# Partition-major host layout for the second and third bottom weights and the third and fourth top weights, with matching load DMAs

A Trainium2 kernel in raw Bass, reviewed for correctness before it was run.

## The reference

~~~python
import numpy as np
import jax
import jax.numpy as jnp
def _softmax(x, axis=-1):
    return jax.nn.softmax(x, axis=axis)
def _gelu(x):
    return jax.nn.gelu(x, approximate=True)
def _silu(x):
    return jax.nn.silu(x)
def _sigmoid(x):
    return jax.nn.sigmoid(x)
def _layernorm(x, axis=-1, eps=1e-05):
    m = jnp.mean(x, axis=axis, keepdims=True)
    v = jnp.var(x, axis=axis, keepdims=True)
    return (x - m) / jnp.sqrt(v + eps)
def _scatter_add(tgt, idx, src, axis=0):
    return tgt.at[idx].add(src)
def _segment_sum(src, seg, n):
    return jax.ops.segment_sum(src, seg, n)
kernel_name = 'mk_rec_standalone_d1_rec_r8_6c65bb'
def setup_inputs(seed: int=0):
    np.random.seed(seed)
    _w = jnp.asarray
    def _rec_inputs():
        import jax
        import jax.numpy as jnp
        _rk = jax.random.key(seed)
        r_dense_x = -0.00338568 + 1.0005 * jax.random.normal(jax.random.fold_in(_rk, 1), (512, 13), jnp.float32)
        r_cat_idx = jnp.stack([jax.random.randint(jax.random.fold_in(jax.random.fold_in(_rk, 2), 0), (512,), 2, 12500, jnp.int32), jax.random.randint(jax.random.fold_in(jax.random.fold_in(_rk, 2), 1), (512,), 1, 99999, jnp.int32), jax.random.randint(jax.random.fold_in(jax.random.fold_in(_rk, 2), 2), (512,), 0, 12500, jnp.int32), jax.random.randint(jax.random.fold_in(jax.random.fold_in(_rk, 2), 3), (512,), 5, 12500, jnp.int32), jax.random.randint(jax.random.fold_in(jax.random.fold_in(_rk, 2), 4), (512,), 20, 99993, jnp.int32), jax.random.randint(jax.random.fold_in(jax.random.fold_in(_rk, 2), 5), (512,), 0, 99993, jnp.int32), jax.random.randint(jax.random.fold_in(jax.random.fold_in(_rk, 2), 6), (512,), 2, 99999, jnp.int32), jax.random.randint(jax.random.fold_in(jax.random.fold_in(_rk, 2), 7), (512,), 2, 99995, jnp.int32), jax.random.randint(jax.random.fold_in(jax.random.fold_in(_rk, 2), 8), (512,), 0, 99999, jnp.int32), jax.random.randint(jax.random.fold_in(jax.random.fold_in(_rk, 2), 9), (512,), 2, 99986, jnp.int32), jax.random.randint(jax.random.fold_in(jax.random.fold_in(_rk, 2), 10), (512,), 4, 99999, jnp.int32), jax.random.randint(jax.random.fold_in(jax.random.fold_in(_rk, 2), 11), (512,), 15, 99999, jnp.int32), jax.random.randint(jax.random.fold_in(jax.random.fold_in(_rk, 2), 12), (512,), 0, 99989, jnp.int32), jax.random.randint(jax.random.fold_in(jax.random.fold_in(_rk, 2), 13), (512,), 5, 99990, jnp.int32), jax.random.randint(jax.random.fold_in(jax.random.fold_in(_rk, 2), 14), (512,), 2, 99996, jnp.int32), jax.random.randint(jax.random.fold_in(jax.random.fold_in(_rk, 2), 15), (512,), 3, 99994, jnp.int32), jax.random.randint(jax.random.fold_in(jax.random.fold_in(_rk, 2), 16), (512,), 0, 99998, jnp.int32), jax.random.randint(jax.random.fold_in(jax.random.fold_in(_rk, 2), 17), (512,), 13, 99998, jnp.int32), jax.random.randint(jax.random.fold_in(jax.random.fold_in(_rk, 2), 18), (512,), 10, 12498, jnp.int32), jax.random.randint(jax.random.fold_in(jax.random.fold_in(_rk, 2), 19), (512,), 0, 99999, jnp.int32), jax.random.randint(jax.random.fold_in(jax.random.fold_in(_rk, 2), 20), (512,), 0, 99995, jnp.int32), jax.random.randint(jax.random.fold_in(jax.random.fold_in(_rk, 2), 21), (512,), 1, 99998, jnp.int32), jax.random.randint(jax.random.fold_in(jax.random.fold_in(_rk, 2), 22), (512,), 1, 99997, jnp.int32), jax.random.randint(jax.random.fold_in(jax.random.fold_in(_rk, 2), 23), (512,), 2, 99989, jnp.int32), jax.random.randint(jax.random.fold_in(jax.random.fold_in(_rk, 2), 24), (512,), 6, 12500, jnp.int32), jax.random.randint(jax.random.fold_in(jax.random.fold_in(_rk, 2), 25), (512,), 2, 99995, jnp.int32)], axis=1)
        return (r_dense_x, r_cat_idx)
    r_dense_x, r_cat_idx = _rec_inputs()
    def _L0_rec_setup():
        import jax, jax.numpy as jnp
        import numpy as np
        N_CAT, N_CONT, E, VOCAB = (26, 13, 128, 12500)
        B = 2048
        DENSE_DIMS = [512, 256]
        TOP_DIMS = [1024, 1024, 512, 256]
        N_PAIRS = (N_CAT + 1) * N_CAT // 2
        TOP_IN = N_PAIRS + E
        def _dense_params(key, dims):
            Ws, bs, ks = ([], [], jax.random.split(key, len(dims) - 1))
            for i, k in enumerate(ks):
                fan_in, fan_out = (dims[i], dims[i + 1])
                Ws.append(jax.random.normal(k, (fan_in, fan_out), jnp.float32) / np.sqrt(fan_in).astype(np.float32))
                bs.append(jnp.zeros((fan_out,), jnp.float32))
            return (Ws, bs)
        key = jax.random.key(seed)
        k_x, k_i, k_e, k_b, k_t = jax.random.split(key, 5)
        dense_x = jax.random.normal(k_x, (B, N_CONT), jnp.float32)
        cat_idx = jax.random.randint(k_i, (B, N_CAT), 0, VOCAB, jnp.int64)
        emb_table = jax.random.normal(k_e, (N_CAT, VOCAB, E), jnp.float32) * 0.01
        (Wd1, Wd2, Wdf), (bd1, bd2, bdf) = _dense_params(k_b, [N_CONT] + DENSE_DIMS + [E])
        (Wt1, Wt2, Wt3, Wt4, Wo), (bt1, bt2, bt3, bt4, bo) = _dense_params(k_t, [TOP_IN] + TOP_DIMS + [1])
        return dict(dense_x=dense_x, cat_idx=cat_idx, emb_table=emb_table, Wd1=Wd1, bd1=bd1, Wd2=Wd2, bd2=bd2, Wdf=Wdf, bdf=bdf, Wt1=Wt1, bt1=bt1, Wt2=Wt2, bt2=bt2, Wt3=Wt3, bt3=bt3, Wt4=Wt4, bt4=bt4, Wo=Wo, bo=bo)
    _L0_rec_all = _L0_rec_setup()
    _L0_rec_in = {k: v for k, v in _L0_rec_all.items() if k in ('emb_table', 'Wd1', 'bd1', 'Wd2', 'bd2', 'Wdf', 'bdf', 'Wt1', 'bt1', 'Wt2', 'bt2', 'Wt3', 'bt3', 'Wt4', 'bt4', 'Wo', 'bo')}
    del _L0_rec_all
    return {'r_dense_x': r_dense_x, 'r_cat_idx': r_cat_idx, 'L0_rec_emb_table': _L0_rec_in['emb_table'], 'L0_rec_Wd1': _L0_rec_in['Wd1'], 'L0_rec_bd1': _L0_rec_in['bd1'], 'L0_rec_Wd2': _L0_rec_in['Wd2'], 'L0_rec_bd2': _L0_rec_in['bd2'], 'L0_rec_Wdf': _L0_rec_in['Wdf'], 'L0_rec_bdf': _L0_rec_in['bdf'], 'L0_rec_Wt1': _L0_rec_in['Wt1'], 'L0_rec_bt1': _L0_rec_in['bt1'], 'L0_rec_Wt2': _L0_rec_in['Wt2'], 'L0_rec_bt2': _L0_rec_in['bt2'], 'L0_rec_Wt3': _L0_rec_in['Wt3'], 'L0_rec_bt3': _L0_rec_in['bt3'], 'L0_rec_Wt4': _L0_rec_in['Wt4'], 'L0_rec_bt4': _L0_rec_in['bt4'], 'L0_rec_Wo': _L0_rec_in['Wo'], 'L0_rec_bo': _L0_rec_in['bo']}
def reference(r_dense_x, r_cat_idx, L0_rec_emb_table, L0_rec_Wd1, L0_rec_bd1, L0_rec_Wd2, L0_rec_bd2, L0_rec_Wdf, L0_rec_bdf, L0_rec_Wt1, L0_rec_bt1, L0_rec_Wt2, L0_rec_bt2, L0_rec_Wt3, L0_rec_bt3, L0_rec_Wt4, L0_rec_bt4, L0_rec_Wo, L0_rec_bo):
    import jax
    import jax.numpy as jnp
    def _L0_rec_ref(dense_x, cat_idx, emb_table, Wd1, bd1, Wd2, bd2, Wdf, bdf, Wt1, bt1, Wt2, bt2, Wt3, bt3, Wt4, bt4, Wo, bo):
        import jax, jax.numpy as jnp
        import numpy as np
        N_CAT, N_CONT, E, VOCAB = (26, 13, 128, 12500)
        B = 2048
        DENSE_DIMS = [512, 256]
        TOP_DIMS = [1024, 1024, 512, 256]
        N_PAIRS = (N_CAT + 1) * N_CAT // 2
        TOP_IN = N_PAIRS + E
        def _dense_params(key, dims):
            Ws, bs, ks = ([], [], jax.random.split(key, len(dims) - 1))
            for i, k in enumerate(ks):
                fan_in, fan_out = (dims[i], dims[i + 1])
                Ws.append(jax.random.normal(k, (fan_in, fan_out), jnp.float32) / np.sqrt(fan_in).astype(np.float32))
                bs.append(jnp.zeros((fan_out,), jnp.float32))
            return (Ws, bs)
        fm = emb_table[jnp.arange(N_CAT)[None, :], cat_idx]
        h = jax.nn.relu(dense_x @ Wd1 + bd1)
        h = jax.nn.relu(h @ Wd2 + bd2)
        dense = jax.nn.relu(h @ Wdf + bdf)
        Z = jnp.concatenate([fm, dense[:, None, :]], axis=1)
        S = jnp.einsum('bie,bje->bij', Z, Z)
        iu, ju = np.triu_indices(N_CAT + 1, k=1)
        interactions = S[:, iu, ju]
        x = jnp.concatenate([interactions, dense], axis=-1)
        x = jax.nn.relu(x @ Wt1 + bt1)
        x = jax.nn.relu(x @ Wt2 + bt2)
        x = jax.nn.relu(x @ Wt3 + bt3)
        x = jax.nn.relu(x @ Wt4 + bt4)
        return jax.nn.sigmoid(x @ Wo + bo)
    y = _L0_rec_ref(r_dense_x, r_cat_idx, L0_rec_emb_table, L0_rec_Wd1, L0_rec_bd1, L0_rec_Wd2, L0_rec_bd2, L0_rec_Wdf, L0_rec_bdf, L0_rec_Wt1, L0_rec_bt1, L0_rec_Wt2, L0_rec_bt2, L0_rec_Wt3, L0_rec_bt3, L0_rec_Wt4, L0_rec_bt4, L0_rec_Wo, L0_rec_bo)
    return y
_drawn_inputs = setup_inputs
def setup_inputs(seed=0):
    import zlib
    import numpy as np
    out = dict(_drawn_inputs(seed))
    spreads = {'L0_rec_bd1': (0.0, 0.8),
     'L0_rec_bd2': (0.0, 0.8),
     'L0_rec_bdf': (0.0, 0.8),
     'L0_rec_bt1': (0.0, 0.731),
     'L0_rec_bt2': (0.0, 0.285),
     'L0_rec_bt3': (0.0, 0.524),
     'L0_rec_bt4': (0.0, 0.8)}
    factors = {'r_dense_x': 4.758,
     'L0_rec_emb_table': 8.0,
     'L0_rec_Wd1': 5.207,
     'L0_rec_Wd2': 5.439,
     'L0_rec_Wdf': 3.865,
     'L0_rec_Wt1': 4.142,
     'L0_rec_Wt2': 2.74,
     'L0_rec_Wt3': 4.233,
     'L0_rec_Wt4': 3.12,
     'L0_rec_Wo': 4.006}
    for name, (base, spread) in spreads.items():
        noise = np.random.default_rng([zlib.crc32(name.encode()), seed]).standard_normal(out[name].shape)
        drawn = base * np.exp(spread * noise) if base else spread * noise
        out[name] = jnp.asarray(drawn.astype(out[name].dtype))
    for name, factor in factors.items():
        out[name] = (out[name] * factor).astype(out[name].dtype)
    return out
~~~

## The kernel before

This version passed the check below.

~~~python
import concourse.bass as bass
from concourse import mybir
from contextlib import ExitStack
F32 = mybir.dt.float32
F32R = mybir.dt.float32r
I32 = mybir.dt.int32
U32 = mybir.dt.uint32
ALU = mybir.AluOpType
ACT = mybir.ActivationFunctionType
P = 128
N_CAT, N_CONT, E, VOCAB = 26, 13, 128, 12500
BATCH = 512
TILES = BATCH // P
BOT = [N_CONT, 512, 256, E]
NZ = N_CAT + 1
HALF = NZ // 2
PAIRS = NZ * HALF
PAIR_CHUNKS = 3
IC = NZ // PAIR_CHUNKS
PC = IC * HALF
TOP = [PAIRS + E, 1024, 1024, 512, 256]
M1, M2, M3 = (n // P for n in TOP[1:4])
HALF2 = TOP[2] // 2
Q = 4
GROUPS = P // Q
SQ = 32
SETS = 4
SET = P // SETS
BF = P // SET
SET_BLOCKS = 6
BLOCKS = N_CAT
SET_COLUMNS = TILES * SETS * SET_BLOCKS
GROUP_BLOCKS = [4, 3, 4, 2] * 2
NG = len(GROUP_BLOCKS)
GROUP_FROM = [sum(GROUP_BLOCKS[:g]) for g in range(NG)]
ACT_ZT, DVE_ZT = 8, 6
RING = 34
PRODUCTS_1, PRODUCTS_2, PRODUCTS_3 = 6 * PAIR_CHUNKS, 6 * M1, 3 * M2
FEATURES_1 = [{8: [0]}, {2: [0], 17: [1]}, {2: [0], 17: [1]}, {}]
FEATURES_2 = [{2: [1], 20: [2], 32: [3]}, {16: [2], 26: [3], 46: [4]}, {16: [2], 26: [3], 46: [4]}, {}]
FEATURES_3 = [{2: [4], 16: [5]}, {10: [5]}, {10: [5]}, {}]
GRAMS_2 = [{8: 0, 38: 1}, {4: 0, 32: 1}, {4: 0, 32: 1}, {}]
GRAMS_3 = [{22: 2}, {16: 2}, {16: 2}, {}]
FIRST_COLUMNS = 2 * SET_BLOCKS
TURN_1, TURN_1B = PRODUCTS_1 - 5, 4
TURN_2 = PRODUCTS_2 // 2 + 6
TURN_2B = 6
TURNS = 5
SPLITS = [("w2", 0), ("w2", 1), ("w2", 2), ("w1", 0), ("w1", 1), ("w1", 2)] + [("w2", k) for k in range(3, M1)] + [("w3", k) for k in range(0, M2, 2)]
MID_SPLITS = PAIR_CHUNKS + M1
SPLITS_1 = 1 + SPLITS.index(("w1", 2))
COLS = {}
_at = 0
for _name, _n in (("bd1", 4), ("bd2", 2), ("bdf", 1), ("bo", 1)):
    COLS[_name] = _at
    _at += _n
N_SMALL = _at
ROW2, ROW3, ROW4, ROWO = 0, TOP[2], TOP[2] + TOP[3], TOP[2] + TOP[3] + TOP[4]
N_ROWS = ROWO + TOP[4]
ROW1 = N_ROWS
def block_column(t, i):
    u, i = divmod(BLOCKS * t + i, BLOCKS // 2)
    if i == SET_BLOCKS:
        return SET_COLUMNS + u
    return 2 * SET_BLOCKS * u + (i if i < SET_BLOCKS else i - 1)
def group_of(i):
    return max(g for g in range(NG) if GROUP_FROM[g] <= i)
def at_least(engine, sem, n):
    if n > 0:
        engine.wait_ge(sem, n)
def build(nc, x_t, cat_idx, emb, small, rows_in, wd1, wd2, wdf, wt1, wt2, wt3, wt4, out):
    ctx = ExitStack()
    with ctx:
        def sb(name, shape, dt=F32, where=ctx):
            return where.enter_context(nc.sbuf_tensor(name, shape, dt))
        def pb(name, shape, dt=F32):
            return ctx.enter_context(nc.psum_tensor(name, shape, dt))
        def sem(name):
            return ctx.enter_context(nc.semaphore(name))
        w1h = sb("w1h", [P, PAIR_CHUNKS, TOP[1]], F32R)
        w2h = sb("w2h", [P, M1, TOP[2]], F32R)
        w3h = sb("w3h", [P, M2, TOP[3]], F32R)
        with ExitStack() as whole:
            w1 = sb("w1", [P, PAIR_CHUNKS, TOP[1]], where=whole)
            w2 = sb("w2", [P, M1, TOP[2]], where=whole)
            w3 = sb("w3", [P, M2, TOP[3]], where=whole)
        w1l = sb("w1l", [P, PAIR_CHUNKS, TOP[1]], F32R)
        w2l = sb("w2l", [P, M1, TOP[2]], F32R)
        w3l = sb("w3l", [P, M2, TOP[3]], F32R)
        w4 = sb("w4", [P, M3, TOP[4]])
        sm = sb("sm", [P, N_SMALL])
        bc = sb("bc", [P, N_ROWS])
        rows = sb("rows", [P, RING, E])
        zt = sb("zt", [P, GROUPS // 2, Q, 32])
        xb = sb("xb", [P, NZ + HALF, SQ])
        xp = sb("xp", [P, NZ, HALF])
        raw = sb("raw", [P, 2, HALF2])
        xth = sb("xth", [P, PAIR_CHUNKS, P], F32R)
        xtl = sb("xtl", [P, PAIR_CHUNKS, P], F32R)
        dense_t = sb("dense_t", [P, BATCH])
        pre = sb("pre", [P, TILES, TOP[1]])
        ident = sb("ident", [P, P])
        row_of = sb("row_of", [P, TILES * BLOCKS], I32)
        a3 = sb("a3", [P, M3, P])
        z4 = sb("z4", [P, 2, TOP[4]])
        logits = sb("logits", [P, P])
        probs = sb("probs", [TILES, P])
        table_warm = sb("table_warm", [P, 1])
        with ExitStack() as start:
            w1d = sb("w1d", [P, TOP[1]], where=start)
            bt1 = sb("bt1", [P, TOP[1]], where=start)
            xc = sb("xc", [N_CONT, BATCH], where=start)
            wd2_sb = sb("wd2_sb", [P, 4, BOT[2]], where=start)
            wdf_sb = sb("wdf_sb", [P, 2, BOT[3]], where=start)
            idx = sb("idx", [P, TILES * BLOCKS], I32, where=start)
            idx_clip = sb("idx_clip", [P, TILES * BLOCKS], I32, where=start)
            idx_neg = sb("idx_neg", [P, TILES * BLOCKS], I32, where=start)
            base = sb("base", [P, TILES * BLOCKS], I32, where=start)
            step = sb("step", [P, SET_COLUMNS], I32, where=start)
            quarter = sb("quarter", [P, 1], where=start)
        a1h = sb("a1h", [P, M1, P], F32R)
        a1l = sb("a1l", [P, M1, P], F32R)
        a2h = sb("a2h", [P, M2, P], F32R)
        a2l = sb("a2l", [P, M2, P], F32R)
        wd1_sb = a3[:].rearrange("p a b -> p (a b)")[0:N_CONT, :]
        flat_pre = pre[:].rearrange("p t n -> p (t n)")
        h1 = flat_pre[:, 0:4 * BATCH].rearrange("p (m b) -> p m b", m=4)
        h2 = flat_pre[:, 4 * BATCH:6 * BATCH].rearrange("p (m b) -> p m b", m=2)
        tp = pb("tp", [P, 2, 512])
        gp = pb("gp", [P, 4, 512])
        mp = pb("mp", [P, 2, 512])
        idx_in = sem("idx_in")
        bottom_in = sem("bottom_in")
        small_in = sem("small_in")
        wd2_in = sem("wd2_in")
        w1d_in = sem("w1d_in")
        bt1_in = sem("bt1_in")
        w4_in = sem("w4_in")
        rows_sem = sem("rows_sem")
        w_mid = sem("w_mid")
        w_in = [sem(f"w_in{n}") for n in range(len(SPLITS))]
        step_made = sem("step_made")
        base_made = sem("base_made")
        ident_made = sem("ident_made")
        zeroed = sem("zeroed")
        idx_step = sem("idx_step")
        gathered = [[sem(f"gathered{p}_{g}") for g in range(NG)] for p in range(2)]
        bot_ready = sem("bot_ready")
        bot_out = sem("bot_out")
        pre_ready = sem("pre_ready")
        pre_out = sem("pre_out")
        w_hi = sem("w_hi")
        w_lo = sem("w_lo")
        ft_ready = sem("ft_ready")
        zt_act = sem("zt_act")
        zt_dve = sem("zt_dve")
        gram_ready = sem("gram_ready")
        xb_ready = sem("xb_ready")
        xp_act = sem("xp_act")
        xp_dve = sem("xp_dve")
        pairs_ready = sem("pairs_ready")
        xt_hi = sem("xt_hi")
        xt_lo = sem("xt_lo")
        l1_ready = sem("l1_ready")
        a1_hi = sem("a1_hi")
        a1_lo = sem("a1_lo")
        l2_ready = sem("l2_ready")
        a2_hi = sem("a2_hi")
        a2_lo = sem("a2_lo")
        l3_ready = sem("l3_ready")
        raw_ready = sem("raw_ready")
        turned = sem("turned")
        a3_ready = sem("a3_ready")
        l4_ready = sem("l4_ready")
        z4_ready = sem("z4_ready")
        logits_ready = sem("logits_ready")
        logits_turned = sem("logits_turned")
        probs_ready = sem("probs_ready")
        out_done = sem("out_done")
        def bias(name, m):
            return sm[:, COLS[name] + m:COLS[name] + m + 1]
        def grams_by_column(n):
            return gp[:, 0:2, :].rearrange("p k (g j) -> p j (k g)", j=SQ)[:, 0:n, :]
        def pairs_of(i0, n):
            flat = xb[:].rearrange("p a b -> p (a b)")
            return bass.AP(tensor=flat.tensor, offset=flat.offset + (SQ + 1) * i0 + SQ, ap=[list(flat.ap[0]), [SQ + 1, n], [SQ, HALF]])
        def zt_features(j, f0, f1):
            return zt[:].rearrange("p g q f -> p (g q) f")[:, SET * (j % 2):SET * (j % 2 + 1), f0:f1]
        def transposed(g, n0, nf):
            return gp[:, 2 + g % 2, n0 * SET:(n0 + nf) * SET].rearrange("p (f r) -> p r f", f=nf)
        def split_weights(n):
            name, k = SPLITS[n]
            if name == "w1":
                return [w[0:PC, k, :] for w in (w1, w1h, w1l)]
            if name == "w2":
                return [w[:, k, :] for w in (w2, w2h, w2l)]
            return [w[:, k:k + 2, :].rearrange("p k n -> p (k n)") for w in (w3, w3h, w3l)]
        def split_bank(n):
            rows_of = PC if SPLITS[n][0] == "w1" else P
            return tp[:].rearrange("p k n -> p (k n)")[0:rows_of, :]
        block = ctx.enter_context(nc.Block())
        @block.sync
        def _(sp):
            sp.dma_start(idx[:], cat_idx).then_inc(idx_in, 16)
            sp.dma_start(wd1_sb[:], wd1).then_inc(bottom_in, 16)
            sp.dma_start(xc[:], x_t).then_inc(bottom_in, 16)
            sp.dma_start(sm[:], small).then_inc(small_in, 16)
            sp.dma_start(wd2_sb[:], wd2.rearrange("(k p) n -> p k n", p=P)).then_inc(wd2_in, 16)
            sp.wait_ge(idx_step, 4)
            sp.dma_start(wdf_sb[:], wdf.rearrange("(k p) n -> p k n", p=P)).then_inc(wd2_in, 16)
            def load_to_split(n):
                name, k = SPLITS[n]
                dst = split_weights(n)[0]
                if name == "w1":
                    src = wt1[k * PC:(k + 1) * PC, :]
                elif name == "w2":
                    src = wt2[k * P:(k + 1) * P, :]
                else:
                    src = wt3[k * P:(k + 2) * P, :].rearrange("(k p) n -> p k n", p=P)
                    dst = dst.rearrange("p (k n) -> p k n", k=2)
                sp.dma_start(dst, src).then_inc(w_in[n], 16)
            load_to_split(0)
            sp.dma_start(w1d[:], wt1[PAIRS:PAIRS + E, :]).then_inc(w1d_in, 16)
            load_to_split(1)
            sp.dma_start(bt1[:], bass.AP(tensor=rows_in.tensor, offset=rows_in.offset + ROW1, ap=[[0, P], [1, TOP[1]]])).then_inc(bt1_in, 16)
            for n in range(2, MID_SPLITS):
                sp.wait_ge(w_in[n - 2], 16)
                load_to_split(n)
            sp.wait_ge(gathered[0][NG - 1], 16 * GROUP_BLOCKS[NG - 1])
            sp.dma_start(bc[:], bass.AP(tensor=rows_in.tensor, offset=rows_in.offset, ap=[[0, P], [1, N_ROWS]])).then_inc(rows_sem, 16)
            for n in range(MID_SPLITS, len(SPLITS)):
                if n == MID_SPLITS + 1:
                    sp.wait_ge(rows_sem, 16)
                elif n > MID_SPLITS + 1:
                    sp.wait_ge(w_in[n - 2], 16)
                load_to_split(n)
            sp.wait_ge(w_in[len(SPLITS) - 1], 16)
            sp.dma_start(w4[:], wt4.rearrange("(k p) n -> p k n", p=P)).then_inc(w4_in, 16)
            sp.wait_ge(probs_ready, 1)
            sp.dma_start(out.rearrange("(t p) c -> t (p c)", p=P), probs[:]).then_inc(out_done, 16)
            sp.wait_ge(out_done, 16)
        @block.gpsimd
        def _(pool):
            pool.iota(step[:], pattern=[[0, SETS * TILES], [VOCAB, SET_BLOCKS]], base=0, channel_multiplier=0).then_inc(step_made, 1)
            pool.memset(ident[:], 0.0).then_inc(ident_made, 1)
            pool.wait_ge(ident_made, 1)
            pool.affine_select(out=ident[:], in_=ident[:], compare_op=ALU.not_equal, fill=1.0, base=0,
                               pattern=[[-1, P]], channel_multiplier=1).then_inc(ident_made, 1)
            pool.wait_ge(idx_step, 4)
            for t in range(TILES):
                for i in range(BLOCKS):
                    n = BLOCKS * t + i
                    if n >= RING:
                        before, was = divmod(n - RING, BLOCKS)
                        pool.wait_ge(ft_ready, NG * before + group_of(was) + 1)
                    if t == 0 and i == SET_BLOCKS:
                        pool.wait_ge(idx_step, 8)
                    c = block_column(t, i)
                    pool.indirect_dma_start(
                        out=rows[:, n % RING, :], out_offset=None, in_=emb.rearrange("c v e -> (c v) e"),
                        in_offset=bass.IndirectOffsetOnAxis(ap=row_of[:, c:c + 1].bitcast(U32), axis=0),
                    ).then_inc(gathered[t % 2][group_of(i)], 16)
        @block.tensor
        def _(pe):
            def bottom():
                pe.wait_ge(bottom_in, 32)
                n = 0
                for m in range(4):
                    at_least(pe, bot_out, n - 1)
                    pe.matmul(mp[:, n % 2, :], wd1_sb[:, m * P:(m + 1) * P], xc[:], start=True, stop=True).then_inc(bot_ready, 1)
                    n += 1
                pe.wait_ge(wd2_in, 32)
                for m in range(2):
                    at_least(pe, bot_out, n - 1)
                    for k in range(4):
                        if m == 0:
                            pe.wait_ge(bot_out, k + 1)
                        last = pe.matmul(mp[:, n % 2, :], wd2_sb[:, k, m * P:(m + 1) * P], h1[:, k, :], start=(k == 0), stop=(k == 3))
                    last.then_inc(bot_ready, 1)
                    n += 1
                for k in range(2):
                    pe.wait_ge(bot_out, 4 + k + 1)
                    last = pe.matmul(mp[:, n % 2, :], wdf_sb[:, k, :], h2[:, k, :], start=(k == 0), stop=(k == 1))
                last.then_inc(bot_ready, 1)
            def dense_products(n):
                t, h = divmod(n, 2)
                if n == 0:
                    pe.wait_ge(bot_out, 7)
                elif n >= 2:
                    pe.wait_ge(pre_out, n - 1)
                pe.matmul(mp[:, (n + 1) % 2, :], dense_t[:, t * P:(t + 1) * P], w1d[:, h * 512:(h + 1) * 512], start=True, stop=True).then_inc(pre_ready, 1)
            def transpose_features(t, g):
                i0, nb = GROUP_FROM[g], GROUP_BLOCKS[g]
                pe.wait_ge(gathered[t % 2][g], 16 * nb * (t // 2 + 1))
                if g == 2:
                    pe.wait_ge(zt_act, ACT_ZT * t + 1)
                elif g == 3:
                    pe.wait_ge(zt_dve, DVE_ZT * t + 2)
                elif g == 4:
                    pe.wait_ge(zt_act, ACT_ZT * t + 3)
                elif g == 5:
                    pe.wait_ge(zt_dve, DVE_ZT * t + 3)
                elif g == 6:
                    pe.wait_ge(zt_act, ACT_ZT * t + 5)
                elif g == 7:
                    pe.wait_ge(zt_dve, DVE_ZT * t + 5)
                for n in range(nb):
                    last = pe.transpose(gp[:, 2 + g % 2, n * P:(n + 1) * P], rows[:, (BLOCKS * t + i0 + n) % RING, :], ident[:])
                last.then_inc(ft_ready, 1)
            def grams(t, j):
                pe.wait_ge(zt_act, ACT_ZT * t + 2 * (j + 1))
                pe.wait_ge(zt_dve, DVE_ZT * t + (1, 3, 4, 6)[j])
                for g in range(GROUPS // SETS * j, GROUPS // SETS * (j + 1)):
                    for q in range(Q):
                        c = SQ * (g % 16)
                        last = pe.matmul(gp[SQ * q:SQ * (q + 1), g // 16, c:c + NZ], zt[:, g % 16, q, :], zt[:, g % 16, q, 0:NZ], start=True, stop=True)
                last.then_inc(gram_ready, 1)
            def transpose_pairs(t):
                for c in range(PAIR_CHUNKS):
                    if c == 0:
                        pe.wait_ge(xp_act, t + 1)
                        pe.wait_ge(xb_ready, 2 * (t + 1))
                    if c == 1:
                        pe.wait_ge(xp_dve, t + 1)
                    src = xp[:, IC * c:IC * (c + 1), :].rearrange("p i d -> p (i d)")
                    last = pe.transpose(gp[0:PC, 1, c * P:(c + 1) * P], src, ident[:])
                last.then_inc(pairs_ready, 1)
            def layer_1(t):
                for n in range(PRODUCTS_1):
                    for g in FEATURES_1[t].get(n, ()):
                        transpose_features(t + 1, g)
                    if n == 0:
                        if t == 0:
                            pe.wait_ge(w_lo, SPLITS_1)
                            pe.wait_ge(pre_out, 2 * TILES)
                        pe.wait_ge(xt_hi, t + 1)
                    if n == 2 * PAIR_CHUNKS:
                        pe.wait_ge(xt_lo, t + 1)
                    if n == PRODUCTS_1 // 2:
                        at_least(pe, z4_ready, t)
                    if n == TURN_1:
                        if t == 0:
                            pe.wait_ge(w_lo, MID_SPLITS)
                        turn(t, 0)
                    h, r = divmod(n, PRODUCTS_1 // 2)
                    c, part = (r // 2, r % 2) if r < 2 * PAIR_CHUNKS else (r - 2 * PAIR_CHUNKS, 2)
                    a, w = ((xth, w1h), (xth, w1l), (xtl, w1h))[part]
                    last = pe.matmul(mp[:, h, :], a[0:PC, c, :], w[0:PC, c, h * 512:(h + 1) * 512], start=(r == 0), stop=(r == PRODUCTS_1 // 2 - 1))
                    if r == PRODUCTS_1 // 2 - 1:
                        last.then_inc(l1_ready, 1)
            def turn(t, i):
                pe.wait_ge(raw_ready, TURNS * t + i + 1)
                for c in range(4):
                    last = pe.transpose(tp[:, i % 2, c * P:(c + 1) * P], raw[:, i % 2, c * P:(c + 1) * P], ident[:])
                last.then_inc(turned, 1)
            def layer_2(t):
                for n in range(PRODUCTS_2):
                    for g in FEATURES_2[t].get(n, ()):
                        transpose_features(t + 1, g)
                    if n in GRAMS_2[t]:
                        grams(t + 1, GRAMS_2[t][n])
                    if n == TURN_1B:
                        turn(t, 1)
                    if n == TURN_2:
                        turn(t, 2)
                    h, k, part = n // (3 * M1), n % (3 * M1) // 3, n % 3
                    cols = slice(h * HALF2, (h + 1) * HALF2)
                    if h == 0 and k % 4 == 0 and part == 0:
                        pe.wait_ge(a1_hi, 2 * t + k // 4 + 1)
                    if h == 0 and k % 4 == 0 and part == 2:
                        pe.wait_ge(a1_lo, 2 * t + k // 4 + 1)
                    a, w = ((a1h, w2h), (a1h, w2l), (a1l, w2h))[part]
                    last = pe.matmul(mp[:, h, :], a[:, k, :], w[:, k, cols], start=(k == 0 and part == 0), stop=(k == M1 - 1 and part == 2))
                    if k == M1 - 1 and part == 2:
                        last.then_inc(l2_ready, 1)
            def layer_3(t):
                if t == 0:
                    pe.wait_ge(w_lo, len(SPLITS))
                for n in range(PRODUCTS_3):
                    for g in FEATURES_3[t].get(n, ()):
                        transpose_features(t + 1, g)
                    if n in GRAMS_3[t]:
                        grams(t + 1, GRAMS_3[t][n])
                    if n == TURN_2B:
                        turn(t, 3)
                    k, part = n // 3, n % 3
                    if k % 4 == 0 and part == 0:
                        pe.wait_ge(a2_hi, 2 * t + k // 4 + 1)
                    if k % 4 == 0 and part == 2:
                        pe.wait_ge(a2_lo, 2 * t + k // 4 + 1)
                    a, w = ((a2h, w3h), (a2h, w3l), (a2l, w3h))[part]
                    last = pe.matmul(mp[:, 0, :], a[:, k, :], w[:, k, :], start=(n == 0), stop=(n == PRODUCTS_3 - 1))
                last.then_inc(l3_ready, 1)
            def layer_4(t):
                if t == 0:
                    pe.wait_ge(w4_in, 16)
                for k in range(M3):
                    if t < TILES - 1 and k == 0:
                        pe.wait_ge(a3_ready, t + 1)
                    if t == TILES - 1 and k % 2 == 0:
                        pe.wait_ge(a3_ready, t + 1 + k // 2)
                    last = pe.matmul(mp[:, 1, 0:TOP[4]], a3[:, k, :], w4[:, k, :], start=(k == 0), stop=(k == M3 - 1))
                last.then_inc(l4_ready, 1)
            bottom()
            pe.wait_ge(ident_made, 2)
            transpose_features(0, 0)
            transpose_features(0, 1)
            pe.wait_ge(w1d_in, 16)
            for m in range(2):
                dense_products(m)
            transpose_features(0, 2)
            grams(0, 0)
            transpose_features(0, 3)
            dense_products(2)
            grams(0, 1)
            transpose_features(0, 4)
            for m in range(3, 5):
                dense_products(m)
            transpose_features(0, 5)
            dense_products(5)
            grams(0, 2)
            dense_products(6)
            transpose_features(0, 6)
            transpose_features(0, 7)
            grams(0, 3)
            dense_products(7)
            transpose_pairs(0)
            for t in range(TILES - 1):
                layer_1(t)
                layer_2(t)
                layer_3(t)
                transpose_features(t + 1, 6)
                turn(t, 4)
                transpose_features(t + 1, 7)
                grams(t + 1, 3)
                layer_4(t)
                transpose_pairs(t + 1)
            t = TILES - 1
            layer_1(t)
            layer_2(t)
            layer_3(t)
            for h in range(2):
                pe.wait_ge(raw_ready, TURNS * t + 4 + h + 1)
                for c in range(2):
                    last = pe.transpose(tp[:, h, c * P:(c + 1) * P], raw[:, 0, (2 * h + c) * P:(2 * h + c + 1) * P], ident[:])
                last.then_inc(turned, 1)
            layer_4(t)
            pe.wait_ge(logits_ready, TILES)
            pe.transpose(mp[:, 0, 0:P], logits[:], ident[:]).then_inc(logits_turned, 1)
        @block.scalar
        def _(sc):
            def split_hi(n):
                weights, high, _ = split_weights(n)
                sc.wait_ge(w_in[n], 16)
                sc.copy(high, weights).then_inc(w_hi, 1)
                if n < MID_SPLITS:
                    at_least(sc, w_lo, n)
                    sc.copy(split_bank(n).bitcast(F32R), weights).then_inc(w_mid, 1)
            def bottom_out(n):
                name, m, dst = (("bd1", n, h1[:, n, :]) if n < 4 else ("bd2", n - 4, h2[:, n - 4, :]) if n < 6 else ("bdf", 0, dense_t[:]))
                sc.wait_ge(bot_ready, n + 1)
                sc.activation(dst, mp[:, n % 2, :], ACT.Relu, bias=bias(name, m)).then_inc(bot_out, 1)
            def features(t, g):
                j = g // 2
                sc.wait_ge(ft_ready, NG * t + g + 1)
                at_least(sc, gram_ready, SETS * t + j - 1)
                sc.copy(zt_features(j, 0, 16), transposed(g, 0, 16)).then_inc(zt_act, 1)
                if t == 0 and g == 0:
                    sc.wait_ge(bot_out, 7)
                n = GROUPS // SETS
                sc.copy(zt[:, n * (j % 2):n * (j % 2 + 1), :, N_CAT].rearrange("p g q -> p q g"),
                        dense_t[:, t * P:(t + 1) * P].rearrange("p (q g) -> p q g", q=Q)[:, :, n * j:n * (j + 1)]).then_inc(zt_act, 1)
            def pairs_out(t):
                sc.wait_ge(xb_ready, 2 * t + 1)
                sc.copy(xp[:, 0:NZ - HALF, :], pairs_of(0, NZ - HALF)).then_inc(xp_act, 1)
                sc.wait_ge(pairs_ready, t + 1)
                sc.copy(xth[0:PC, :, :].rearrange("p c b -> p (c b)"), gp[0:PC, 1, 0:PAIR_CHUNKS * P]).then_inc(xt_hi, 1)
            def layer_1_hi(t, h):
                sc.wait_ge(turned, TURNS * t + h + 1)
                sc.activation(a1h[:, 4 * h:4 * h + 4, :].rearrange("p m b -> p (m b)"), tp[:, h, :], ACT.Relu).then_inc(a1_hi, 1)
            def layer_2_hi(t, h):
                sc.wait_ge(turned, TURNS * t + 2 + h + 1)
                sc.activation(a2h[:, 4 * h:4 * h + 4, :].rearrange("p m b -> p (m b)"), tp[:, h, :], ACT.Relu).then_inc(a2_hi, 1)
            def relu_3(t):
                sc.wait_ge(turned, TURNS * t + 5)
                sc.activation(a3[:].rearrange("p m b -> p (m b)"), tp[:, 0, :], ACT.Relu).then_inc(a3_ready, 1)
            def sigmoid():
                sc.wait_ge(logits_turned, 1)
                sc.activation(probs[:], mp[0:TILES, 0, 0:P], ACT.Sigmoid, bias=sm[0:TILES, COLS["bo"]:COLS["bo"] + 1]).then_inc(probs_ready, 1)
            sc.wait_ge(ident_made, 2)
            sc.activation(table_warm[:], ident[:, 0:1], ACT.Sigmoid)
            sc.wait_ge(small_in, 16)
            for n in range(4):
                bottom_out(n)
            split_hi(0)
            split_hi(1)
            bottom_out(4)
            split_hi(2)
            bottom_out(5)
            bottom_out(6)
            sc.wait_ge(zeroed, 2)
            features(0, 0)
            split_hi(3)
            features(0, 2)
            split_hi(4)
            features(0, 4)
            for n in range(5, 8):
                split_hi(n)
            features(0, 6)
            split_hi(8)
            pairs_out(0)
            split_hi(9)
            split_hi(10)
            for t in range(TILES - 1):
                for n in range(PRODUCTS_1):
                    for g in FEATURES_1[t].get(n, ()):
                        if g % 2 == 0:
                            features(t + 1, g)
                layer_1_hi(t, 0)
                for n in range(PRODUCTS_2):
                    if n == TURN_1B:
                        layer_1_hi(t, 1)
                        if t == 0:
                            split_hi(11)
                            split_hi(12)
                            split_hi(13)
                    for g in FEATURES_2[t].get(n, ()):
                        if g % 2 == 0:
                            features(t + 1, g)
                    if n == TURN_2:
                        if t == 0:
                            split_hi(14)
                        layer_2_hi(t, 0)
                for n in range(PRODUCTS_3):
                    for g in FEATURES_3[t].get(n, ()):
                        if g % 2 == 0:
                            features(t + 1, g)
                    if n == TURN_2B:
                        layer_2_hi(t, 1)
                features(t + 1, 6)
                relu_3(t)
                pairs_out(t + 1)
            t = TILES - 1
            layer_1_hi(t, 0)
            layer_1_hi(t, 1)
            layer_2_hi(t, 0)
            layer_2_hi(t, 1)
            for h in range(2):
                sc.wait_ge(turned, TURNS * t + 4 + h + 1)
                sc.activation(a3[:, 2 * h:2 * h + 2, :].rearrange("p m b -> p (m b)"), tp[:, h, 0:2 * P], ACT.Relu).then_inc(a3_ready, 1)
            sigmoid()
        @block.vector
        def _(ve):
            for k in range(BF):
                ve.memset(quarter[SET * k:SET * (k + 1), :], float(k * VOCAB)).then_inc(base_made, 1)
                ve.memset(base[SET * k:SET * (k + 1), SET_COLUMNS:], (BF * SET_BLOCKS + k % 2) * VOCAB).then_inc(base_made, 1)
            ve.wait_ge(step_made, 1)
            ve.wait_ge(base_made, 2 * BF)
            ve.tensor_scalar(base[:, 0:SET_COLUMNS], step[:], float(BF), quarter[:], ALU.mult, ALU.add).then_inc(base_made, 1)
            ve.wait_ge(idx_in, 16)
            ve.wait_ge(base_made, 2 * BF + 1)
            for n, cols in enumerate((slice(0, FIRST_COLUMNS), slice(FIRST_COLUMNS, TILES * BLOCKS))):
                ve.tensor_scalar(idx_clip[:, cols], idx[:, cols], float(-VOCAB), float(VOCAB - 1), ALU.max, ALU.min).then_inc(idx_step, 1)
                ve.wait_ge(idx_step, 4 * n + 1)
                ve.tensor_scalar(idx_neg[:, cols], idx_clip[:, cols], 0.0, float(VOCAB), ALU.is_lt, ALU.mult).then_inc(idx_step, 1)
                ve.tensor_tensor(idx[:, cols], idx_clip[:, cols], base[:, cols], ALU.add).then_inc(idx_step, 1)
                ve.wait_ge(idx_step, 4 * n + 3)
                ve.tensor_tensor(row_of[:, cols], idx[:, cols], idx_neg[:, cols], ALU.add).then_inc(idx_step, 1)
            ve.memset(zt[:, :, :, NZ:SQ], 0.0).then_inc(zeroed, 1)
            ve.memset(logits[:], 0.0).then_inc(zeroed, 1)
            def split_lo(n):
                weights, high, low = split_weights(n)
                if n < MID_SPLITS:
                    ve.wait_ge(w_mid, n + 1)
                    ve.tensor_tensor(low, weights, split_bank(n), ALU.subtract).then_inc(w_lo, 1)
                else:
                    ve.wait_ge(w_hi, n + 1)
                    ve.tensor_tensor(low, weights, high.bitcast(F32), ALU.subtract).then_inc(w_lo, 1)
            def dense_products_out(n):
                t, h = divmod(n, 2)
                if n == 0:
                    ve.wait_ge(bt1_in, 16)
                ve.wait_ge(pre_ready, n + 1)
                ve.tensor_tensor(pre[:, t, h * 512:(h + 1) * 512], mp[:, (n + 1) % 2, :], bt1[:, h * 512:(h + 1) * 512], ALU.add).then_inc(pre_out, 1)
            def features(t, g):
                j = g // 2
                ve.wait_ge(ft_ready, NG * t + g + 1)
                if g % 4 == 1:
                    at_least(ve, gram_ready, SETS * t + j - 1)
                    ve.tensor_copy(zt_features(j, 16, N_CAT), transposed(g, 0, 10)).then_inc(zt_dve, 1)
                    at_least(ve, gram_ready, SETS * t + j)
                    ve.tensor_copy(zt_features(j + 1, 24, N_CAT), transposed(g, 10, 2)).then_inc(zt_dve, 1)
                else:
                    at_least(ve, gram_ready, SETS * t + j - 1)
                    ve.tensor_copy(zt_features(j, 16, 24), transposed(g, 0, 8)).then_inc(zt_dve, 1)
            def turn_sums(t):
                ve.wait_ge(gram_ready, SETS * (t + 1))
                for x, n in ((xb[:, 0:NZ, :], NZ), (xb[:, NZ:NZ + HALF, :], HALF)):
                    ve.transpose(x, grams_by_column(n)).then_inc(xb_ready, 1)
                ve.wait_ge(xb_ready, 2 * (t + 1))
                ve.tensor_copy(xp[:, NZ - HALF:NZ, :], pairs_of(NZ - HALF, HALF)).then_inc(xp_dve, 1)
            def pairs_lo(t):
                ve.wait_ge(xt_hi, t + 1)
                ve.tensor_tensor(xtl[0:PC, :, :].rearrange("p c b -> p (c b)"), gp[0:PC, 1, 0:PAIR_CHUNKS * P],
                                 xth[0:PC, :, :].rearrange("p c b -> p (c b)").bitcast(F32), ALU.subtract).then_inc(xt_lo, 1)
            def layer_1_sum(t, h):
                ve.wait_ge(l1_ready, 2 * t + h + 1)
                ve.tensor_tensor(raw[:, h, :], mp[:, h, :], pre[:, t, h * 512:(h + 1) * 512], ALU.add).then_inc(raw_ready, 1)
            def layer_1_lo(t, h):
                ve.wait_ge(a1_hi, 2 * t + h + 1)
                ve.scalar_tensor_tensor(out=a1l[:, 4 * h:4 * h + 4, :].rearrange("p m b -> p (m b)"), in0=tp[:, h, :], scalar=0.0,
                                        in1=a1h[:, 4 * h:4 * h + 4, :].rearrange("p m b -> p (m b)").bitcast(F32),
                                        op0=ALU.max, op1=ALU.subtract).then_inc(a1_lo, 1)
            def layer_2_sum(t, h):
                ve.wait_ge(l2_ready, 2 * t + h + 1)
                ve.tensor_tensor(raw[:, h, :], mp[:, h, :], bc[:, ROW2 + h * HALF2:ROW2 + (h + 1) * HALF2], ALU.add).then_inc(raw_ready, 1)
            def layer_2_lo(t, h):
                ve.wait_ge(a2_hi, 2 * t + h + 1)
                ve.scalar_tensor_tensor(out=a2l[:, 4 * h:4 * h + 4, :].rearrange("p m b -> p (m b)"), in0=tp[:, h, :], scalar=0.0,
                                        in1=a2h[:, 4 * h:4 * h + 4, :].rearrange("p m b -> p (m b)").bitcast(F32),
                                        op0=ALU.max, op1=ALU.subtract).then_inc(a2_lo, 1)
            def layer_3_sum(t):
                ve.wait_ge(l3_ready, t + 1)
                ve.tensor_tensor(raw[:, 0, :], mp[:, 0, :], bc[:, ROW3:ROW3 + TOP[3]], ALU.add).then_inc(raw_ready, 1)
            def last_layers(t):
                ve.wait_ge(l4_ready, t + 1)
                ve.tensor_tensor(z4[:, 0, :], mp[:, 1, 0:TOP[4]], bc[:, ROW4:ROW4 + TOP[4]], ALU.add).then_inc(z4_ready, 1)
                ve.wait_ge(z4_ready, t + 1)
                ve.scalar_tensor_tensor(out=z4[:, 1, :], in0=z4[:, 0, :], scalar=0.0, in1=bc[:, ROWO:ROWO + TOP[4]], op0=ALU.max,
                                        op1=ALU.mult, accum_out=logits[:, t:t + 1]).then_inc(logits_ready, 1)
            for n in range(3):
                split_lo(n)
            features(0, 1)
            dense_products_out(0)
            dense_products_out(1)
            features(0, 3)
            split_lo(3)
            dense_products_out(2)
            split_lo(4)
            dense_products_out(3)
            dense_products_out(4)
            features(0, 5)
            split_lo(5)
            dense_products_out(5)
            dense_products_out(6)
            split_lo(6)
            split_lo(7)
            features(0, 7)
            turn_sums(0)
            dense_products_out(7)
            split_lo(8)
            pairs_lo(0)
            split_lo(9)
            for t in range(TILES - 1):
                for n in range(PRODUCTS_1):
                    for g in FEATURES_1[t].get(n, ()):
                        if g % 2:
                            features(t + 1, g)
                    if n == PRODUCTS_1 // 2:
                        layer_1_sum(t, 0)
                        if t == 0:
                            split_lo(10)
                layer_1_lo(t, 0)
                layer_1_sum(t, 1)
                for n in range(PRODUCTS_2):
                    if n == TURN_1B:
                        layer_1_lo(t, 1)
                        if t == 0:
                            for k in range(11, 14):
                                split_lo(k)
                            ve.wait_ge(rows_sem, 16)
                    if n == PRODUCTS_2 // 2:
                        layer_2_sum(t, 0)
                    for g in FEATURES_2[t].get(n, ()):
                        if g % 2:
                            features(t + 1, g)
                    if n == TURN_2:
                        if t == 0:
                            split_lo(14)
                        layer_2_lo(t, 0)
                layer_2_sum(t, 1)
                for n in range(PRODUCTS_3):
                    for g in FEATURES_3[t].get(n, ()):
                        if g % 2:
                            features(t + 1, g)
                    if n == TURN_2B:
                        layer_2_lo(t, 1)
                layer_3_sum(t)
                features(t + 1, 7)
                turn_sums(t + 1)
                last_layers(t)
                pairs_lo(t + 1)
            t = TILES - 1
            layer_1_sum(t, 0)
            layer_1_lo(t, 0)
            layer_1_sum(t, 1)
            layer_1_lo(t, 1)
            for h in range(2):
                layer_2_sum(t, h)
                layer_2_lo(t, h)
            ve.wait_ge(l3_ready, t + 1)
            for h in range(2):
                ve.tensor_tensor(raw[:, 0, 2 * h * P:2 * (h + 1) * P], mp[:, 0, 2 * h * P:2 * (h + 1) * P],
                                 bc[:, ROW3 + 2 * h * P:ROW3 + 2 * (h + 1) * P], ALU.add).then_inc(raw_ready, 1)
            last_layers(t)
def pair_rows():
    rows = []
    for i in range(NZ):
        for d in range(1, HALF + 1):
            lo, hi = sorted((i, (i + d) % NZ))
            rows.append(lo * (2 * NZ - lo - 1) // 2 + hi - lo - 1)
    return rows
def kernel(**inputs):
    import numpy as np
    import concourse.bacc as bacc
    from concourse.bass_utils import run_bass_kernel_spmd as run
    a = {k.replace("L0_rec_", ""): np.asarray(v) for k, v in inputs.items()}
    small = np.concatenate([np.broadcast_to(a[n], (P, 1)) if n == "bo" else a[n].reshape(-1, P).T for n in COLS], axis=1)
    order = pair_rows() + list(range(PAIRS, PAIRS + E))
    by_set = a["r_cat_idx"].reshape(TILES, Q, SETS, GROUPS // SETS, N_CAT).transpose(0, 2, 3, 1, 4).reshape(TILES, SETS, SET, N_CAT)
    blocks = by_set[..., :BF * SET_BLOCKS].reshape(TILES, SETS, SET, SET_BLOCKS, BF).transpose(4, 2, 0, 1, 3).reshape(P, -1)
    shared = by_set[..., BF * SET_BLOCKS:].reshape(2 * TILES, 2, SET, 2).transpose(1, 3, 2, 0).reshape(P, -1)
    laid_out = {
        "x_t": a["r_dense_x"].T, "cat_idx": np.concatenate([blocks, shared], axis=1), "emb": a["emb_table"], "small": small,
        "rows": np.concatenate([a[n].reshape(1, -1) for n in ("bt2", "bt3", "bt4", "Wo", "bt1")], axis=1), "wd1": a["Wd1"], "wd2": a["Wd2"], "wdf": a["Wdf"],
        "wt1": a["Wt1"][order], "wt2": a["Wt2"], "wt3": a["Wt3"], "wt4": a["Wt4"],
    }
    nc = bacc.Bacc("TRN2", target_bir_lowering=False, num_devices=1, dynamic_dma_scratch_size=8192)
    arrays, args = {}, []
    for name, x in laid_out.items():
        x = np.ascontiguousarray(x)
        arrays[f"in_{name}"] = x
        args.append(nc.dram_tensor(f"in_{name}", x.shape, mybir.dt.from_np(x.dtype), kind="ExternalInput").ap())
    args.append(nc.dram_tensor("out_0", (BATCH, 1), F32, kind="ExternalOutput").ap())
    build(nc, *args)
    r = run(nc, [arrays], core_ids=[0])
    return r.results[0]["out_0"]
~~~

## The change

The host rearranges `Wd2`, `Wdf`, `Wt3` and `Wt4` so that everything one SBUF partition needs lies contiguously in DRAM. Each load then becomes a plain two-dimensional copy with one long run per partition, in place of a strided `(k p) n -> p k n` gather of shorter rows. The SBUF tensors, the compute and the semaphores stay as they were. The aim is fewer, larger descriptors and faster weight loads.

~~~diff
--- before.py
+++ after.py
@@ -204,21 +204,20 @@
             sp.dma_start(idx[:], cat_idx).then_inc(idx_in, 16)
             sp.dma_start(wd1_sb[:], wd1).then_inc(bottom_in, 16)
             sp.dma_start(xc[:], x_t).then_inc(bottom_in, 16)
             sp.dma_start(sm[:], small).then_inc(small_in, 16)
-            sp.dma_start(wd2_sb[:], wd2.rearrange("(k p) n -> p k n", p=P)).then_inc(wd2_in, 16)
+            sp.dma_start(wd2_sb[:].rearrange("p k n -> p (k n)"), wd2).then_inc(wd2_in, 16)
             sp.wait_ge(idx_step, 4)
-            sp.dma_start(wdf_sb[:], wdf.rearrange("(k p) n -> p k n", p=P)).then_inc(wd2_in, 16)
+            sp.dma_start(wdf_sb[:].rearrange("p k n -> p (k n)"), wdf).then_inc(wd2_in, 16)
             def load_to_split(n):
                 name, k = SPLITS[n]
                 dst = split_weights(n)[0]
                 if name == "w1":
                     src = wt1[k * PC:(k + 1) * PC, :]
                 elif name == "w2":
                     src = wt2[k * P:(k + 1) * P, :]
                 else:
-                    src = wt3[k * P:(k + 2) * P, :].rearrange("(k p) n -> p k n", p=P)
-                    dst = dst.rearrange("p (k n) -> p k n", k=2)
+                    src = wt3[:, k // 2, :]
                 sp.dma_start(dst, src).then_inc(w_in[n], 16)
             load_to_split(0)
             sp.dma_start(w1d[:], wt1[PAIRS:PAIRS + E, :]).then_inc(w1d_in, 16)
             load_to_split(1)
@@ -234,9 +233,9 @@
                 elif n > MID_SPLITS + 1:
                     sp.wait_ge(w_in[n - 2], 16)
                 load_to_split(n)
             sp.wait_ge(w_in[len(SPLITS) - 1], 16)
-            sp.dma_start(w4[:], wt4.rearrange("(k p) n -> p k n", p=P)).then_inc(w4_in, 16)
+            sp.dma_start(w4[:].rearrange("p k n -> p (k n)"), wt4).then_inc(w4_in, 16)
             sp.wait_ge(probs_ready, 1)
             sp.dma_start(out.rearrange("(t p) c -> t (p c)", p=P), probs[:]).then_inc(out_done, 16)
             sp.wait_ge(out_done, 16)
         @block.gpsimd
@@ -709,8 +708,10 @@
         for d in range(1, HALF + 1):
             lo, hi = sorted((i, (i + d) % NZ))
             rows.append(lo * (2 * NZ - lo - 1) // 2 + hi - lo - 1)
     return rows
+def by_partition(w):
+    return w.reshape(-1, P, w.shape[1]).transpose(1, 0, 2).reshape(P, -1)
 def kernel(**inputs):
     import numpy as np
     import concourse.bacc as bacc
     from concourse.bass_utils import run_bass_kernel_spmd as run
@@ -721,10 +722,10 @@
     blocks = by_set[..., :BF * SET_BLOCKS].reshape(TILES, SETS, SET, SET_BLOCKS, BF).transpose(4, 2, 0, 1, 3).reshape(P, -1)
     shared = by_set[..., BF * SET_BLOCKS:].reshape(2 * TILES, 2, SET, 2).transpose(1, 3, 2, 0).reshape(P, -1)
     laid_out = {
         "x_t": a["r_dense_x"].T, "cat_idx": np.concatenate([blocks, shared], axis=1), "emb": a["emb_table"], "small": small,
-        "rows": np.concatenate([a[n].reshape(1, -1) for n in ("bt2", "bt3", "bt4", "Wo", "bt1")], axis=1), "wd1": a["Wd1"], "wd2": a["Wd2"], "wdf": a["Wdf"],
-        "wt1": a["Wt1"][order], "wt2": a["Wt2"], "wt3": a["Wt3"], "wt4": a["Wt4"],
+        "rows": np.concatenate([a[n].reshape(1, -1) for n in ("bt2", "bt3", "bt4", "Wo", "bt1")], axis=1), "wd1": a["Wd1"], "wd2": by_partition(a["Wd2"]), "wdf": by_partition(a["Wdf"]),
+        "wt1": a["Wt1"][order], "wt2": a["Wt2"], "wt3": by_partition(a["Wt3"]).reshape(P, M2 // 2, -1), "wt4": by_partition(a["Wt4"]),
     }
     nc = bacc.Bacc("TRN2", target_bir_lowering=False, num_devices=1, dynamic_dma_scratch_size=8192)
     arrays, args = {}, []
     for name, x in laid_out.items():
~~~

## The check

The check is the build for the chip, then a run in the instruction-level simulator with its race detector on. The run must end, and the outputs must be finite and agree with the reference within bounds. The ways it can end:

A. it passes
B. a data race: two accesses to the same memory (SBUF, PSUM or DRAM) that nothing orders, a PSUM bank conflict among them
C. a semaphore race: a wait that different increments can meet, or an increment or clear that is not ordered with a wait and can change what the wait sees
D. deadlock or hang: instructions wait on each other for ever, whether the build finds the cycle, the simulator stops, or the run times out
E. NaN or inf turns up in an output or on the way
F. wrong values: finite, but they differ from the reference by more than the check allows
G. a read of memory that was never written or still holds another tile's data, or an access out of bounds
H. the build refuses the kernel: no space, an operand or instruction that the hardware rules do not allow, or a check of the builder such as low-precision accumulation
I. the chip stops the program with an error

## The review, before the run

The change touches four DRAM tensors and the DMAs that read them. The risk is in layout first, then in ordering if the loads finish at different times.

**Layout of `by_partition`.** It reshapes to `(-1, P, n)`, transposes to `(P, k, n)` and flattens, so element `[p, k*n_cols + n]` is `W[k*128 + p, n]`. The old `rearrange("(k p) n -> p k n", p=P)` put the same element at `[p, k, n]`.
- `wd2`: (512, 256) becomes (128, 1024). The target `wd2_sb` is `[P, 4, 256]`, flattened to 1024. Safe.
- `wdf`: (256, 128) becomes (128, 256). The target is `[P, 2, 128]`. Safe.
- `wt4`: (512, 256) becomes (128, 1024). With `M3 = 4`, `w4` is `[P, 4, 256]`. Safe.

**`wt3`, the place that deserves the least trust.** Here a second reshape and a changed slice must agree. (1024, 512) becomes (128, 4096), then `.reshape(P, M2 // 2, -1)` gives (128, 4, 1024).
- The load for `("w3", k)`, k = 0, 2, 4, 6, reads `wt3[:, k // 2, :]`. Word j on partition p is flat column `k*512 + j`, which is `Wt3[(k + j//512)*128 + p, j % 512]`.
- The destination is `w3[:, k:k + 2, :]` already flattened by `split_weights`, so word j lands at `w3[p, k + j//512, j % 512]`. They match.
- Dropping the `dst.rearrange` is right, since source and destination are both `[128, 1024]`.
- `layer_3` still pairs `a2h[:, k, :]` with `w3h[:, k, :]`.

**Other consumers.** No other code reads these DRAM tensors. `wt1`, `wt2` and `wd1` keep both their layout and their slicing. Compute still indexes the three-dimensional SBUF tensors, such as `wd2_sb[:, k, m * P:(m + 1) * P]`.

**Build rules.** All operands stay fp32 and partitions come from dim 0. Each last dimension is contiguous, 1 KiB or 4 KiB per partition. The `wt2` loads already had the shape `[128, 1024]`. Integer indexing of an AP is already used, as in `h1[:, k, :]`. `np.ascontiguousarray` is applied before the DRAM tensor is declared. SBUF and PSUM allocation is untouched.

**Semaphores.**
- Each DMA still adds 16. `wd2_in` gets 16 + 16 and PE waits for 32, so neither load alone can satisfy it.
- Each split has its own `w_in[n]`; the w3 splits are n = 11 to 14 of 15. The SP throttle waits on `rows_sem`, `w_in[11]`, `w_in[12]` and then `w_in[14]`, all issued earlier.
- `w4_in` gets one 16 and has one wait for 16.

**Reuse of memory if loads arrive earlier or later.**
- `w3l` occupies the bytes of `w3`. `split_lo` for n >= 11 waits `w_hi` at n + 1, which follows ACT's wait on `w_in[n]`; this does not depend on DMA speed.
- `wd2_sb` and `wdf_sb` share bytes with `a2h` and `a2l`. Those are written only after the first half of layer 2, which follows `bottom()` through `bot_out`, `pre_out` and the `l1_ready` and `turned` chain.
- `tp` is shared between `split_bank` and `turn`. `pe.wait_ge(w_lo, MID_SPLITS)` stands before the first turn, and `at_least(sc, w_lo, n)` guards each rewrite.
- The `gp` and `mp` banks are guarded by `zt_act`, `zt_dve`, `pre_out` and `raw_ready` among others, none of which this change touches.

No ordering edge was removed and nothing was ordered only by load duration.

**Uninitialised reads.** Every word of `wd2_sb`, `wdf_sb`, `w3` and `w4` is still written in full.

**Numerics.** The SBUF contents are bit for bit the same as before, so the products and sums are too.

Chances: A 0.95, B 0.015, C 0.005, D 0.005, E 0.002, F 0.01, G 0.003, H 0.009, I 0.001.

Forecast: A

## The result

The version passed the check. It also gave the right result on a Trainium2 chip.

## Which parts matter

Each of these was run through the same check:

- the change without its part at lines 208 to 210 (from `sp.dma_start(wd2_sb[:], wd2.rearrange("(k p) n -> p k n", p=P)).then_i`) of the kernel before: passed the check
- the change without its part at lines 219 to 220 (from `src = wt3[k * P:(k + 2) * P, :].rearrange("(k p) n -> p k n", p=P)`) of the kernel before: was refused by the build ("IndexError: slice (Some(0), Some(256), None) for dimension 0 is out of range [0, 128] for [128, 4, 1024] /   line 737, in kernel: build(nc, *args) /   line 202, in build: @block.sync")
- the change without its part at lines 238 to 238 (from `sp.dma_start(w4[:], wt4.rearrange("(k p) n -> p k n", p=P)).then_inc(w`) of the kernel before: passed the check

## Why

The change moves a permutation from the load DMAs to the host. It holds because both forms put the same word at the same SBUF address and no semaphore changed.

**The host permutation.** `w.reshape(-1, P, w.shape[1]).transpose(1, 0, 2).reshape(P, -1)` puts `W[k*128 + p, n]` at row p, column `k*n_cols + n`. The old `rearrange("(k p) n -> p k n", p=P)` delivered the same element to `[p, k, n]`. `wd2` goes from (512, 256) to (128, 1024), `wdf` from (256, 128) to (128, 256), and `wt4` from (512, 256) to (128, 1024). Each fills its SBUF tensor exactly.

**The wt3 slice.** The host array is (128, 4, 1024), and the load for block pair k reads `src = wt3[:, k // 2, :]`. Since k is even, word j is flat column `k*512 + j`, that is `Wt3[(k + j//512)*128 + p, j % 512]`. The destination from `split_weights` is `w3[:, k:k + 2, :]` flattened, so word j lands at `[p, k + j//512, j % 512]`. The two agree. `layer_3` then pairs `a2h[:, k, :]` with the right rows.

**What the left-out parts show.** Of the three load parts left out, only the wt3 part proved tied to the new host layout by the build. With the old lines back, the first w3 block (k = 0) asks for rows 0 to 255 of a tensor with 128, and the build stops: "slice (Some(0), Some(256), None) for dimension 0 is out of range [0, 128] for [128, 4, 1024]".

The wd2/wdf part and the w4 part can each be left out and the check still passes. The reason follows from the shapes: on a (128, 1024) array, or the (128, 256) one for `wdf`, the old rearrange with `p=P` gives k = 1, so it yields each partition's words in the same order. The build accepted that source against `wd2_sb[:]`, which is `[P, 4, 256]`. For these three tensors the host permutation keeps the values right, and the values do not depend on flattening the SBUF side. Whether the flattening changes the descriptors is not shown.

**A small slip that could hurt.** Dropping `by_partition` for `Wd2` while keeping the flat load would pair a (512, 256) source with a `[128, 1024]` destination of equal element count. If the build accepted it in element order, partition p would receive rows 4p to 4p+3 and the products would be wrong. Not run.

**Ordering.** Every load keeps its increment of 16. `wd2_in` is shared by two loads, and `pe.wait_ge(wd2_in, 32)` asks for the sum of both, so no partial count can satisfy it. `w_in[n]` has one load each, and ACT waits for 16 before `sc.copy(high, weights)`. The vector engine's write of `w3l` waits for `w_hi` at n + 1, which comes after that copy. `w4_in` has one load and one wait. None of these depends on how long a load takes.

**What is not settled.** No timing is shown, so whether the loads became faster is unknown. The host half was never left out alone.

## On a chip

The result states that this version also gave the right values on a Trainium2 chip, so correctness there rests on that run and not only on the simulator. Whether the longer runs save time rests on nothing shown; the Trainium skill's page "DMA: Bandwidth & Descriptors" says one descriptor moves one contiguous run of the last dimension, which supports fewer descriptors but gives no figure for this kernel.

## The review in hindsight

The forecast of A was right. The deciding step was the index calculation for `wt3`, where the review wrote word j of both sides out to `Wt3[(k + j//512)*128 + p, j % 512]` and `w3[p, k + j//512, j % 512]` and found them equal. It also named that load as the place deserving the least trust, and of the three parts left out it is the only one whose removal broke the build.

One argument leans on another. The review called dropping `dst.rearrange` right "since source and destination are both `[128, 1024]`". Two runs with parts left out passed although, by the shapes, source and destination differed, `[128, 1, 1024]` against `[128, 4, 256]`. Equal shape was therefore not needed in those runs, and equal shape alone does not show that the words land in the right order. The review had established that order separately, so its conclusion stands.

## What to carry to other kernels

When a permutation moves from a DMA access pattern to the host, write one element's full path on both sides and compare, including every slice that indexed the old layout. Do not lean on the builder to catch a half-done move: here one stale slice was refused as out of range, while three stale rearranges, left in over two runs, built and passed because they had become harmless. Then confirm that each load still adds the same count and that a semaphore shared by several loads in flight together is waited on for their full sum.
